# A change to a kernel

A Trainium2 kernel in Tile for eight cores. Each change is traced through the code before it is run; then its result is given, and at the end why.

## The inputs

From the reference program:

~~~python
kernel_name = 'mk_flamingo_gated_d1_seqx_r4_59b707'
~~~

The reference program's inputs, by name, type and shape, before any split over the cores:

~~~text
x: bfloat16 [4, 512, 256]
ctx_1024: bfloat16 [4, 512, 256]
g_xattn: bfloat16 [1]
g_ffn: bfloat16 [1]
L0_xattn_wq: bfloat16 [256, 256]
L0_xattn_bq: bfloat16 [256]
L0_xattn_wk: bfloat16 [256, 256]
L0_xattn_bk: bfloat16 [256]
L0_xattn_wv: bfloat16 [256, 256]
L0_xattn_bv: bfloat16 [256]
L0_ffn_Wq: bfloat16 [256, 256]
L0_ffn_Wk_c: bfloat16 [256, 64]
L0_ffn_Wv_c: bfloat16 [256, 64]
L0_ffn_Wk: bfloat16 [64, 256]
L0_ffn_Wv: bfloat16 [64, 256]
L0_ffn_Wo: bfloat16 [256, 256]
L0_ffn_W_shared_in: bfloat16 [256, 1024]
L0_ffn_W_shared_out: bfloat16 [512, 256]
L0_ffn_W1_shared: bfloat16 [256, 1024]
L0_ffn_W2_experts: bfloat16 [8, 512, 256]
L0_ffn_Wg_gate: bfloat16 [256, 2]
L0_ffn_We_gate: bfloat16 [256, 8]
L0_ffn_group_bias: bfloat16 [2]
L0_ffn_expert_bias: bfloat16 [8]
L0_ffn_norm1_w: bfloat16 [256]
L0_ffn_norm2_w: bfloat16 [256]
~~~

## The kernel

This version passes the check below.

~~~python
import contextlib
import numpy as np
import ml_dtypes
import concourse.bass as bass
import concourse.tile as tile
from concourse.masks import make_identity
from concourse import mybir
from concourse.libnrt import (
    PhysicalAddress,
    get_dma_mask_from_physical,
    logical_to_physical_core_id,
)
from concourse.kernels.custom_comms.operand import DstId, remote_transfer
F32 = mybir.dt.float32
F16 = mybir.dt.float16
BF = mybir.dt.bfloat16
AF = mybir.ActivationFunctionType
OP = mybir.AluOpType
AX = mybir.AxisListType
BATCH = ("core_a", "core_b")
def input_shard_spec():
    return {
        "x": (BATCH, "hbm", None),
        "ctx_1024": (BATCH, None, None),
    }
def _tables():
    ident = np.eye(128)
    mask = np.zeros((128, 4, 128), np.float32)
    for h in range(8):
        mask[h * 16:(h + 1) * 16, h % 4, :] = 1
    p = np.arange(128) % 16
    inv = 1.0 / 10000.0 ** (np.arange(0, 16, 2, dtype=np.float32) / 16)
    ang = np.arange(512, dtype=np.float32)[None, :] * inv[p // 2][:, None].astype(np.float32)
    rope = np.stack([np.cos(ang), np.sin(ang)], 1).reshape(128, 2, 2, 256)
    rope = np.ascontiguousarray(rope.transpose(2, 0, 1, 3)).astype(np.float32)
    return ident, mask, rope
def _engines(mask, n, skip=0):
    es = [e for e in range(16) if mask >> e & 1 and not skip >> e & 1][:n]
    assert len(es) == n
    return sum(1 << e for e in es)
SHIFT1 = 10.0
SHIFT2 = 40.0
SUM_MAX = 1e25
class Kern:
    def __init__(self, tc, ins, outs):
        self.tc, self.nc, self.ins, self.outs = tc, tc.nc, ins, outs
    def load(self):
        nc, ins, cp = self.nc, self.ins, self.cp
        _, mask, rope = _tables()
        t = lambda shape, dt, name: cp.tile(shape, dt, name=name)
        I = lambda k: ins["L0_xattn_" + k]
        Fn = lambda k: ins["L0_ffn_" + k]
        bc = lambda ap, n: ap[:].rearrange("(o n) -> o n", o=1).broadcast_to([128, n])
        rows = lambda ap: ap[:, :].rearrange("(c p) o -> p c o", p=128)
        self.x_bf = t([128, 2, 256], BF, "x_bf")
        nc.sync.dma_start(out=self.x_bf[:], in_=ins["x"][0].rearrange("(c p) d -> p c d", p=128))
        self.wnat = {k: t([128, 2, 256], BF, "n" + k) for k in ("wk", "wq", "wv")}
        nc.scalar.dma_start(out=self.wnat["wk"][:], in_=rows(I("wk")))
        nc.sync.dma_start(out=self.wnat["wq"][:], in_=rows(I("wq")))
        self.ctx = t([128, 4, 256], BF, "ctx")
        nc.sync.dma_start(out=self.ctx[:], in_=ins["ctx_1024"][0].rearrange("(c p) d -> p c d", p=128))
        self.bias = t([128, 3, 256], BF, "bias")
        nc.sync.dma_start(out=self.bias[:, 1, :], in_=bc(I("bk"), 256))
        nc.sync.dma_start(out=self.bias[:, 0, :], in_=bc(I("bq"), 256))
        self.mask = t([128, 4, 128], F16, "mask")
        nc.sync.dma_start(out=self.mask[:], in_=nc.inline_tensor(mask.astype(np.float16), name="hmask")[:])
        nc.sync.dma_start(out=self.wnat["wv"][:], in_=rows(I("wv")))
        nc.sync.dma_start(out=self.bias[:, 2, :], in_=bc(I("bv"), 256))
        self.warm = t([128, 1], F32, "warm")
        nc.vector.memset(self.warm[:], 0.0)
        nc.scalar.activation(self.warm[:], self.warm[:], AF.Exp)
        self.ident = t([128, 128], BF, "ident")
        make_identity(nc, self.ident[:])
        self.identh = t([128, 128], F16, "identh")
        nc.gpsimd.tensor_copy(self.identh[:], self.ident[:])
        self.eps = t([128, 1], F32, "eps")
        nc.vector.memset(self.eps[:], 1e-6)
        self.mhalf = t([128, 2], F32, "mhalf")
        nc.gpsimd.memset(self.mhalf[:], -0.5)
        self.avg = t([128, 1], BF, "avg")
        nc.vector.memset(self.avg[:], 1.0 / 128)
        self.idle = t([128, 512], BF, "idle")
        nc.vector.memset(self.idle[:], 0.0)
        self.keep_warm(6)
        self.one = t([128, 1], BF, "one")
        nc.vector.memset(self.one[:], 1.0)
        self.g = t([128, 2], BF, "g")
        self.tg = t([128, 2], F32, "tg")
    def load_weights(self):
        nc = self.nc
        rows = lambda ap: ap[:, :].rearrange("(c p) o -> p c o", p=128)
        self.Wc = self.cp.tile([128, 2, 128], BF, name="Wc")
        nc.sync.dma_start(out=self.Wc[:, :, 0:64], in_=rows(self.ins["L0_ffn_Wk_c"]))
        nc.sync.dma_start(out=self.Wc[:, :, 64:128], in_=rows(self.ins["L0_ffn_Wv_c"]))
    def load_late(self):
        nc, ins, cp = self.nc, self.ins, self.cp
        rope = _tables()[2]
        t = lambda shape, dt, name: cp.tile(shape, dt, name=name)
        Fn = lambda k: ins["L0_ffn_" + k]
        bc = lambda ap, n: ap[:].rearrange("(o n) -> o n", o=1).broadcast_to([128, n])
        rows = lambda ap: ap[:, :].rearrange("(c p) o -> p c o", p=128)
        self.Wkv = t([128, 256], BF, "Wkv")
        nc.sync.dma_start(out=self.Wkv[0:64, :], in_=Fn("Wk")[:, :])
        nc.sync.dma_start(out=self.Wkv[64:128, :], in_=Fn("Wv")[:, :])
        self.Wq = t([128, 2, 256], BF, "Wq")
        nc.sync.dma_start(out=self.Wq[:], in_=rows(Fn("Wq")))
        self.rope = t([128, 2, 256], F32, "rope")
        half = nc.sync.partition_id() % 2
        rt = nc.inline_tensor(rope, name="ropetab")
        nc.sync.dma_start(out=self.rope[:], in_=rt[bass.ds(half, 1)].rearrange("o p a t -> (o p) a t"))
        self.Wo = t([128, 2, 256], BF, "Wo")
        nc.sync.dma_start(out=self.Wo[:], in_=rows(Fn("Wo")))
        nc.gpsimd.dma_start(out=self.g[:, 0:1], in_=bc(ins["g_xattn"], 1))
        nc.gpsimd.dma_start(out=self.g[:, 1:2], in_=bc(ins["g_ffn"], 1))
        self.n1 = t([128, 256], BF, "n1")
        nc.gpsimd.dma_start(out=self.n1[:], in_=bc(Fn("norm1_w"), 256))
        self.n2 = t([128, 256], BF, "n2")
        nc.gpsimd.dma_start(out=self.n2[:], in_=bc(Fn("norm2_w"), 256))
        self.Wg = t([128, 2, 10], BF, "Wg")
        nc.gpsimd.dma_start(out=self.Wg[:, :, 0:2], in_=rows(Fn("Wg_gate")))
        nc.gpsimd.dma_start(out=self.Wg[:, :, 2:10], in_=rows(Fn("We_gate")))
        self.gb = t([128, 10], BF, "gb")
        nc.gpsimd.dma_start(out=self.gb[:, 0:2], in_=bc(Fn("group_bias"), 2))
        nc.gpsimd.dma_start(out=self.gb[:, 2:10], in_=bc(Fn("expert_bias"), 8))
        self.W1 = t([128, 2, 1024], BF, "W1")
        nc.sync.dma_start(out=self.W1[:], in_=rows(Fn("W1_shared")))
        self.Ws = t([128, 2, 1024], BF, "Ws")
        nc.sync.dma_start(out=self.Ws[:], in_=rows(Fn("W_shared_in")))
        self.Wso = t([128, 4, 256], BF, "Wso")
        nc.sync.dma_start(out=self.Wso[:], in_=rows(Fn("W_shared_out")))
        self.W2 = t([128, 8, 4, 256], BF, "W2")
        for j in range(4):
            nc.sync.dma_start(
                out=self.W2[:, 2 * j:2 * j + 2], in_=Fn("W2_experts")[2 * j:2 * j + 2].rearrange("e (c p) d -> p e c d", p=128))
    def evac(self, eng, dst, src, scale=1.0):
        nc = self.nc
        if eng == "act":
            nc.scalar.activation(dst, src, AF.Copy, scale=scale)
        elif scale == 1.0:
            nc.vector.tensor_copy(dst, src)
        else:
            nc.vector.tensor_scalar(dst, src, scale, None, op0=OP.mult)
    def wtile(self, shape, dt, name):
        return self.wp.tile(shape, dt, name=name, tag="w")
    def stile(self, shape, dt, name):
        return self.scp.tile(shape, dt, name=name, tag="s")
    def ftile(self, shape, dt, name):
        return self.fp.tile(shape, dt, name=name, tag="f")
    def otile(self, shape, dt, name):
        return self.op.tile(shape, dt, name=name, tag="o")
    def transpose2(self, dst, src, eng, ps=None):
        nc = self.nc
        if ps is None:
            ps = self.wtile([128, 2, 128], F16, "tps")
        for c in range(2):
            nc.tensor.transpose(ps[:, c, :], src[:, c * 128:(c + 1) * 128], self.identh[:])
        self.evac(eng, dst, ps[:])
    def qblocks(self, dst, qT, grp):
        src = qT.rearrange("p (o t) -> p o t", o=1).broadcast_to([128, 4, 128])
        self.nc.vector.tensor_tensor(dst[:, grp], src, self.mask[:], op=OP.mult)
    def keep_warm(self, n):
        ps = self.wtile([128, 512], F32, "warm_ps")
        for _ in range(n):
            self.nc.tensor.matmul(ps[:], lhsT=self.idle[:, 0:128], rhs=self.idle[:], start=True, stop=True)
    def pad(self, i, n, cols=512):
        if i not in self.score:
            self.score[i] = self.stile([128, 8, 128], F32, "s_ps")
        for _ in range(n):
            self.nc.tensor.matmul(self.score[i][:, 0:cols // 128, :], lhsT=self.idle[:, 0:128], rhs=self.idle[:, 0:cols],
                                  start=True, stop=True)
    def S(self, i, pad=0):
        nc = self.nc
        qblk, grp, kt, _, _, _, shift = self.steps[i]
        self.pad(i, min(pad, 1), pad)
        s = self.score.pop(i)
        for a in range(2):
            r = slice(64 * a, 64 * a + 64)
            nc.tensor.matmul(s[:, 4 * a:4 * a + 4, :], lhsT=kt()[r], rhs=qblk()[r, grp, :, :], start=True, stop=True)
        p = self.pp.tile([128, 8, 128], BF, name="p_sb")
        self.exp = nc.scalar.activation(p[:], s[:], AF.Exp, bias=-shift).ins
        self.probs[i] = p
    def P(self, i):
        nc = self.nc
        _, grp, _, v, o_ps, first, _ = self.steps[i]
        p = self.probs.pop(i)
        for h in range(8):
            nc.tensor.matmul(o_ps()[:, h, :], lhsT=p[:, h, :], rhs=v()[:, grp * 8 + h, :],
                             start=first and h == 0, stop=True, skip_group_check=True)
    def normalized(self, o, o_ps, grp, slot):
        nc = self.nc
        rc = self.rcs[:, slot, grp * 8:grp * 8 + 8].rearrange("p (h o) -> p h o", o=1)
        nc.vector.reciprocal(rc, o_ps[:, :, 16:17])
        nc.vector.tensor_tensor(o.rearrange("p (h e) -> p h e", h=8), o_ps[:, :, 0:16],
                                rc.broadcast_to([128, 8, 16]), op=OP.mult)
    def start(self):
        tc, nc = self.tc, self.nc
        t = lambda shape, dt, name: self.cp.tile(shape, dt, name=name)
        self.rcs = t([128, 4, 16], F32, "rcs")
        st = t([128, 2, 6], F32, "bst")
        mv = t([128, 2, 2], F32, "bmv")
        rs = t([128, 2], F32, "brs")
        for qt in range(2):
            nc.vector.bn_stats(st[:, qt, :], self.x_bf[:, qt, :])
        for qt in range(2):
            nc.vector.bn_aggr(mv[:, qt, :], st[:, qt, :])
        nc.vector.tensor_scalar(rs[:], mv[:, :, 1], 1e-5, None, op0=OP.add)
        self.pow0 = nc.gpsimd.tensor_tensor(rs[:], rs[:], self.mhalf[:], op=OP.pow).ins
        wT = {}
        wT["wk"] = self.wtrans("wk", self.wtile, "dve")
        wT["wq"] = self.wtrans("wq", self.wtile, "act")
        ctxT = [t([128, 2, 256], BF, "ctxT%d" % i) for i in range(2)]
        xn = [t([128, 256], F16, "xn%d" % i) for i in range(2)]
        xnT = [t([128, 2, 128], F16, "xnT%d" % i) for i in range(2)]
        def context(half):
            ps = self.stile([128, 2, 256], BF, "cps")
            for ic in range(2):
                for c in range(2):
                    nc.tensor.transpose(ps[:, ic, c * 128:(c + 1) * 128],
                                        self.ctx[:, 2 * half + c, ic * 128:(ic + 1) * 128], self.ident[:])
            self.evac("act", ctxT[half][:], ps[:])
        for qt in range(2):
            nc.vector.tensor_scalar(xn[qt][:], self.x_bf[:, qt, :], mv[:, qt, 0:1], rs[:, qt:qt + 1],
                                    op0=OP.subtract, op1=OP.mult)
        context(0)
        self.transpose2(xnT[0][:], xn[0][:], "dve", self.otile([128, 2, 128], F16, "xps"))
        bps = self.wtile([128, 4], F32, "bps")
        bcol = t([128, 4], F32, "bcol")
        for j in range(4):
            nc.tensor.matmul(bps[:, j:j + 1], lhsT=self.bias[:, j // 2, (j % 2) * 128:(j % 2 + 1) * 128], rhs=self.avg[:],
                             start=True, stop=True, skip_group_check=True)
        nc.vector.tensor_copy(bcol[:], bps[:])
        context(1)
        kT = [t([128, 512], F16, "kT%d" % g) for g in range(2)]
        qT = [[t([128, 128], F16, "qT%d%d" % (g, i)) for i in range(2)] for g in range(2)]
        self.qblk = [[t([128, 2, 4, 128], F16, "qblk%d%d" % (a, i)) for i in range(2)] for a in range(2)]
        self.kT1 = kT
        self.v1 = [t([128, 16, 17], BF, "v%d" % c) for c in range(4)]
        for c in range(4):
            nc.gpsimd.memset(self.v1[c][:, :, 16:17], 1.0)
        for qt in range(2):
            nc.gpsimd.memset(self.vv[qt][0][:, :, 16:17], 1.0)
        def queries(grp, qt):
            ps = self.wtile([128, 128], F32, "pq")
            for ic in range(2):
                nc.tensor.matmul(ps[:], lhsT=wT["wq"][:, ic, grp * 128:(grp + 1) * 128], rhs=xnT[qt][:, ic, :],
                                 start=(ic == 0), stop=(ic == 1))
            nc.vector.tensor_scalar(qT[grp][qt][:], ps[:], bcol[:, grp:grp + 1], 0.25, op0=OP.add, op1=OP.mult)
            self.qblocks(self.qblk[0][qt], qT[grp][qt][:], grp)
        def keys(grp, half, eng):
            ps = self.wtile([128, 256], F32, "pk")
            for ic in range(2):
                nc.tensor.matmul(ps[:], lhsT=wT["wk"][:, ic, grp * 128:(grp + 1) * 128], rhs=ctxT[half][:, ic, :],
                                 start=(ic == 0), stop=(ic == 1))
            dst, b = kT[grp][:, half * 256:(half + 1) * 256], bcol[:, 2 + grp:3 + grp]
            if eng == "act":
                nc.scalar.activation(dst, ps[:], AF.Identity, bias=b)
            else:
                nc.vector.tensor_scalar(dst, ps[:], b, None, op0=OP.add)
        def values(c):
            ps = (self.wtile if c >= 2 else self.otile)([128, 256], F32, "pv")
            for ic in range(2):
                nc.tensor.matmul(ps[:], lhsT=ctxT[c // 2][:, ic, (c % 2) * 128:(c % 2 + 1) * 128], rhs=wT["wv"][:, ic, :],
                                 start=(ic == 0), stop=(ic == 1))
            nc.vector.tensor_tensor(self.v1[c][:, :, 0:16], ps[:].rearrange("p (h e) -> p h e", h=16),
                                    self.bias[:, 2, :].rearrange("p (h e) -> p h e", h=16), op=OP.add)
        queries(0, 0)
        keys(0, 0, "act")
        keys(0, 1, "act")
        queries(1, 0)
        ps = self.otile([128, 2, 128], BF, "pwc")
        for ic in range(2):
            nc.tensor.transpose(ps[:, ic, :], self.Wc[:, ic, :], self.ident[:])
        self.WcT = t([128, 2, 128], BF, "WcT")
        self.evac("act", self.WcT[:], ps[:])
        self.S(0)
        self.S(1)
        wT["wv"] = self.wtrans("wv", self.otile, "dve")
        keys(1, 0, "dve")
        keys(1, 1, "dve")
        self.S(2)
        values(0)
        values(1)
        values(2)
        self.S(3)
        self.P(0)
        values(3)
        self.S(4)
        self.P(1)
        self.transpose2(xnT[1][:], xn[1][:], "dve")
        self.S(5, 384)
        queries(0, 1)
        queries(1, 1)
        self.S(6)
        self.P(2)
        self.P(3)
    def wtrans(self, k, pool, eng):
        nc = self.nc
        ps = pool([128, 2, 256], BF, "wps")
        for oc in range(2):
            for ic in range(2):
                nc.tensor.transpose(ps[:, ic, oc * 128:(oc + 1) * 128],
                                    self.wnat[k][:, oc, ic * 128:(ic + 1) * 128], self.ident[:])
        w = self.cp.tile([128, 2, 256], BF, name="T" + k)
        self.evac(eng, w[:], ps[:])
        return w
    def compose(self):
        nc = self.nc
        with self.tc.issue_after(self.exp):
            nc.scalar.activation(self.tg[:], self.g[:], AF.Tanh)
        t = lambda shape, dt, name: self.cp.tile(shape, dt, name=name)
        pair = lambda ap: ap.rearrange("p (a two) -> p a two", two=2)
        self.Wqr = t([128, 2, 2, 256], BF, "Wqr")
        with self.tc.issue_after(self.pow0):
            for ic in range(2):
                nc.gpsimd.tensor_scalar(self.Wqr[:, ic, 0, :], self.Wq[:, ic, :], 0.25, None, op0=OP.mult)
                d, s = pair(self.Wqr[:, ic, 1, :]), pair(self.Wqr[:, ic, 0, :])
                nc.gpsimd.tensor_scalar(d[:, :, 0], s[:, :, 1], -1.0, None, op0=OP.mult)
                nc.gpsimd.tensor_copy(d[:, :, 1], s[:, :, 0])
        self.Wkr = t([128, 2, 2, 256], F16, "Wkr")
        self.Wvf = t([128, 2, 256], F16, "Wvf")
        for ic in range(2):
            ps = self.wtile([128, 256], F32, "pwk")
            nc.tensor.matmul(ps[:], lhsT=self.WcT[0:64, ic, :], rhs=self.Wkv[0:64, :], start=True, stop=True)
            nc.vector.tensor_copy(self.Wkr[:, ic, 0, :], ps[:])
            d, s = pair(self.Wkr[:, ic, 1, :]), pair(self.Wkr[:, ic, 0, :])
            nc.gpsimd.tensor_scalar(d[:, :, 0], s[:, :, 1], -1.0, None, op0=OP.mult)
            nc.gpsimd.tensor_copy(d[:, :, 1], s[:, :, 0])
            ps = self.wtile([128, 256], F32, "pwv")
            nc.tensor.matmul(ps[:], lhsT=self.WcT[64:128, ic, :], rhs=self.Wkv[64:128, :], start=True, stop=True)
            nc.vector.tensor_copy(self.Wvf[:, ic, :], ps[:])
            yield
        self.n2g = t([128, 256], F32, "n2g")
        with self.tc.issue_after(self.pow):
            nc.gpsimd.tensor_scalar(self.n2g[:], self.n2[:], self.tg[:, 1:2], None, op0=OP.mult)
    def middle(self, qt, exchange=True):
        nc, sp = self.nc, self.sp
        ev = "act" if qt else "dve"
        x1 = self.x1[qt]
        st = sp.tile([128, 2, 6], F32, name="cst")
        o = sp.tile([128, 256], F32, name="o_sb")
        for grp in range(2):
            gs = slice(grp * 128, (grp + 1) * 128)
            self.normalized(o[:, gs], self.o1[qt, grp], grp, qt)
            nc.vector.scalar_tensor_tensor(x1[:, gs], o[:, gs], self.tg[:, 0:1], self.x_bf[:, qt, gs], op0=OP.mult, op1=OP.add)
            nc.vector.bn_stats(st[:, grp, :], x1[:, gs])
            if grp == 0:
                yield
        mv = sp.tile([128, 2], F32, name="cmv")
        nc.vector.bn_aggr(mv[:], st[:])
        rs = sp.tile([128, 1], F32, name="crs")
        nc.vector.tensor_scalar(rs[:], mv[:, 1:2], 1e-5, None, op0=OP.add)
        self.pow = nc.gpsimd.tensor_tensor(rs[:], rs[:], self.mhalf[:, 0:1], op=OP.pow).ins
        srch = sp.tile([128, 256], F16, name="srch")
        nc.vector.tensor_scalar(srch[:], x1[:], mv[:, 0:1], rs[:], op0=OP.subtract, op1=OP.mult)
        yield
        srcT = sp.tile([128, 2, 128], F16, name="srcT")
        self.transpose2(srcT[:], srch[:], "dve")
        yield
        rt = self.rope[:, :, qt * 128:(qt + 1) * 128]
        kown, vown = self.kk[qt][0], self.vv[qt][0]
        for g, n in [(0, 2)] if qt == 0 else [(0, 1), (1, 1)]:
            self.rotated(kown, self.Wkr, srcT, rt, g, n)
        yield
        ps = self.wtile([128, 256], F32, "pv2")
        for ic in range(2):
            nc.tensor.matmul(ps[:], lhsT=srcT[:, ic, :], rhs=self.Wvf[:, ic, :], start=(ic == 0), stop=(ic == 1))
        self.evac(ev, vown[:, :, 0:16], ps[:].rearrange("p (h e) -> p h e", h=16))
        if exchange:
            self.send([qt], self.cc.sems[qt])
        yield
        q2T = sp.tile([128, 2, 128], F16, name="q2T")
        self.rotated(q2T, self.Wqr, srcT, rt, 0, 2)
        for grp in range(2):
            self.qblocks(self.qblk[1][qt], q2T[:, grp, :], grp)
        nc.gpsimd.tensor_scalar(self.src[qt][:], x1[:], mv[:, 0:1], rs[:], op0=OP.subtract, op1=OP.mult)
    def rotated(self, dst, w, srcT, rt, g0, n):
        nc = self.nc
        ps = self.wtile([128, n, 2, 128], F32, "prot")
        for g in range(n):
            for a in range(2):
                for ic in range(2):
                    nc.tensor.matmul(ps[:, g, a, :], lhsT=w[:, ic, a, (g0 + g) * 128:(g0 + g + 1) * 128], rhs=srcT[:, ic, :],
                                     start=(ic == 0), stop=(ic == 1), skip_group_check=True)
        m = self.sp.tile([128, n, 2, 128], F16, name="rot%d" % n)
        rt = rt.rearrange("p (o a) t -> p o a t", o=1).broadcast_to([128, n, 2, 128])
        nc.vector.tensor_tensor(m[:], ps[:], rt, op=OP.mult)
        nc.vector.tensor_tensor(dst[:, g0:g0 + n, :], m[:, :, 0, :], m[:, :, 1, :], op=OP.add)
    def arms(self):
        for arm in self.tc.SwitchCoreId([mybir.EngineType.Pool], n=256):
            par = arm.node_id_4 & 1
            phys = [logical_to_physical_core_id(arm.logical - arm.logical % 8 + r, par, trn_type="TRN2") for r in range(8)]
            yield arm, phys, arm.logical % 8
    def send(self, qts, sem):
        cc = self.cc
        for arm, phys, me in self.arms():
            pa = PhysicalAddress.from_phys(phys[me ^ 1])
            mask = get_dma_mask_from_physical(phys[me], phys[me ^ 1])
            to = [DstId(rid=arm.pa.rid, pnc=pa.pnc)]
            m1 = _engines(mask, 8)
            m2 = _engines(mask, 8, m1)
            for qt in qts:
                (kown, koth), (vown, voth) = self.kk[qt], self.vv[qt]
                cc.remote_dma_fused([
                    remote_transfer(dst_ids=to, dma_engine_mask=m1, remote_sem=sem.sem, src=kown[:], dst=koth[:]),
                    remote_transfer(dst_ids=to, dma_engine_mask=m2, remote_sem=sem.sem, src=vown[:], dst=voth[:]),
                ])
        cc.wait_inc(sem, 16 * len(qts), acquire=[a for qt in qts for a in (self.kk[qt][1][:], self.vv[qt][1][:])])
    def rms_scale(self, u, name, eng):
        nc, sp = self.nc, self.sp
        junk = sp.tile([128, 256], BF, name="junk")
        ss = sp.tile([128, 1], F32, name="ss" + name)
        if eng == "act":
            nc.scalar.activation(junk[:], u, AF.Square, scale=1.0 / 16, accum_out=ss[:])
        else:
            nc.vector.scalar_tensor_tensor(junk[:], u, 1.0 / 256, u, op0=OP.mult, op1=OP.mult, accum_out=ss[:])
        rs = sp.tile([128, 1], F32, name="rr" + name)
        nc.vector.tensor_scalar(rs[:], ss[:], 1e-6, None, op0=OP.add)
        nc.gpsimd.tensor_tensor(rs[:], rs[:], self.mhalf[:, 0:1], op=OP.pow)
        return rs
    def behind(self):
        return self.tc.issue_after(self.hold) if self.hold is not None else contextlib.nullcontext()
    def swiglu(self, w, fT, name, pool):
        nc, sp = self.nc, self.sp
        ps = []
        for a in range(2):
            p = (self.wtile if self.fp is None else self.ftile)([128, 4, 128], F32, name + "ab"[a])
            for c in range(4):
                for ic in range(2):
                    nc.tensor.matmul(p[:, c, :], lhsT=w[:, ic, a * 512 + c * 128:a * 512 + (c + 1) * 128],
                                     rhs=fT[:, ic, :], start=(ic == 0), stop=(ic == 1), skip_group_check=True)
            ps.append(p)
            if a == 0:
                th = sp.tile([128, 4, 128], F32, name="th")
                with self.behind():
                    nc.scalar.activation(th[:], ps[0][:], AF.Tanh, scale=0.5)
                yield
        h = sp.tile([128, 4, 128], BF, name="hT" + name)
        u = sp.tile([128, 4, 128], F32, name="su")
        nc.vector.scalar_tensor_tensor(u[:], th[:], 1.0, ps[0][:], op0=OP.add, op1=OP.mult)
        if pool:
            bb = sp.tile([128, 4, 128], F32, name="bb")
            self.half = nc.scalar.activation(bb[:], ps[1][:], AF.Copy, scale=0.5).ins
            nc.gpsimd.tensor_tensor(h[:], u[:], bb[:], op=OP.mult)
        else:
            nc.vector.scalar_tensor_tensor(h[:], u[:], 0.5, ps[1][:], op0=OP.mult, op1=OP.mult)
        return h
    def gates(self, fT, tile):
        nc, sp = self.nc, self.sp
        ps = tile([128, 10], F32, "pg")
        for ic in range(2):
            nc.tensor.matmul(ps[:], lhsT=fT[:, ic, :], rhs=self.Wg[:, ic, :], start=(ic == 0), stop=(ic == 1))
        lg = sp.tile([128, 10], F32, name="lg")
        nc.vector.tensor_tensor(lg[:], ps[:], self.gb[:], op=OP.add)
        yield
        ng = sp.tile([128, 1], F32, name="ng")
        nc.vector.tensor_reduce(ng[:], lg[:, 0:2], axis=AX.X, op=OP.max, negate=True)
        pen = sp.tile([128, 2], F32, name="pen")
        nc.vector.tensor_scalar(pen[:, 0:1], lg[:, 0:1], lg[:, 1:2], -1e30, op0=OP.is_lt, op1=OP.mult)
        nc.vector.tensor_scalar(pen[:, 1:2], lg[:, 0:1], lg[:, 1:2], -1e30, op0=OP.is_ge, op1=OP.mult)
        eg = sp.tile([128, 2], F32, name="eg")
        sg = sp.tile([128, 1], F32, name="sg")
        with self.behind():
            nc.scalar.activation(eg[:], lg[:, 0:2], AF.Exp, bias=ng[:], accum_out=sg[:])
        le = sp.tile([128, 2, 4], F32, name="le")
        nc.vector.tensor_tensor(le[:], lg[:, 2:10].rearrange("p (a b) -> p a b", a=2),
                                pen[:].rearrange("p (a o) -> p a o", o=1).broadcast_to([128, 2, 4]), op=OP.add)
        lef = le[:].rearrange("p a b -> p (a b)")
        yield
        m8 = sp.tile([128, 8], F32, name="m8")
        nc.vector.max(m8[:], lef)
        yield
        ne = sp.tile([128, 1], F32, name="ne")
        nc.vector.tensor_scalar(ne[:], m8[:, 0:1], -1.0, None, op0=OP.mult)
        nc.vector.memset(m8[:, 2:8], 3e38)
        ee = sp.tile([128, 8], F32, name="ee")
        se = sp.tile([128, 1], F32, name="se")
        with self.behind():
            self.gate = nc.scalar.activation(ee[:], lef, AF.Exp, bias=ne[:], accum_out=se[:]).ins
        rep = sp.tile([128, 8], F32, name="rep")
        nc.vector.match_replace(out=rep[:], in_to_replace=m8[:], in_values=lef, imm_value=3.3e38)
        yield
        den = sp.tile([128, 1], F32, name="den")
        nc.vector.tensor_tensor(den[:], sg[:], se[:], op=OP.mult)
        nc.vector.reciprocal(den[:], den[:])
        keep = sp.tile([128, 8], F32, name="keep")
        nc.vector.scalar_tensor_tensor(keep[:], rep[:], 3.2e38, ee[:], op0=OP.is_ge, op1=OP.mult)
        yield
        w = sp.tile([128, 8], F32, name="wexp")
        nc.vector.tensor_scalar(w[:], keep[:], den[:], None, op0=OP.mult)
        self.wexp = w
    def ffn(self, qt):
        nc, sp = self.nc, self.sp
        ev = "act" if qt else "dve"
        tile = self.wtile
        sa = sp.tile([128, 256], F16, name="sa")
        for grp in range(2):
            self.normalized(sa[:, grp * 128:(grp + 1) * 128], self.o2[qt, grp], grp, 2 + qt)
            yield
        saT = sp.tile([128, 2, 128], F16, name="saT")
        self.transpose2(saT[:], sa[:], "dve", tile([128, 2, 128], F16, "tps"))
        yield
        ps = tile([128, 256], F32, "po")
        for ic in range(2):
            nc.tensor.matmul(ps[:], lhsT=saT[:, ic, :], rhs=self.Wo[:, ic, :], start=(ic == 0), stop=(ic == 1))
        u = sp.tile([128, 256], F32, name="u1")
        nc.vector.tensor_tensor(u[:], ps[:], self.src[qt][:], op=OP.add)
        yield
        rs = self.rms_scale(u[:], "a", ev)
        f = sp.tile([128, 256], F16, name="f16")
        nc.vector.scalar_tensor_tensor(f[:], u[:], rs[:], self.n1[:], op0=OP.mult, op1=OP.mult)
        fT = sp.tile([128, 2, 128], F16, name="fT")
        self.transpose2(fT[:], f[:], ev, tile([128, 2, 128], F16, "tps"))
        yield
        half = self.swiglu(self.W1, fT, "h1", False)
        next(half)
        for _ in self.gates(fT, tile):
            pass
        w = self.wexp
        yield
        h = yield from half
        yield
        acc = sp.tile([128, 256], F32, name="acc")
        expert = lambda ep, e0, n: [nc.tensor.matmul(ep, lhsT=h[:, c, :], rhs=self.W2[:, e0:e0 + n, c, :],
                                                     start=(c == 0), stop=(c == 3)) for c in range(4)]
        ys = []
        def pairs():
            for b in range(3):
                ep = self.ftile([128, 2, 256], F32, "pe")[:, :, :]
                expert(ep, 2 * b, 2)
                for j in range(2):
                    e = 2 * b + j
                    if b != 2:
                        y = sp.tile([128, 256], F16, name="ye%d" % e)
                        nc.scalar.activation(y[:], ep[:, j, :], AF.Copy, scale=w[:, e:e + 1])
                        ys.append(y)
                    elif j == 0:
                        nc.vector.tensor_scalar(acc[:], ep[:, j, :], w[:, e:e + 1], None, op0=OP.mult)
                    else:
                        nc.vector.scalar_tensor_tensor(acc[:], ep[:, j, :], w[:, e:e + 1], acc[:], op0=OP.mult, op1=OP.add)
                yield
        sh = yield from self.swiglu(self.Ws, fT, "h2", True)
        if qt == 1:
            dm = sp.tile([128, 1], F32, name="dm")
            with self.tc.issue_after(self.half), self.tc.issue_after(self.gate):
                nc.scalar.activation(dm[:], self.eps[:], AF.Sqrt)
        yield
        yield from pairs()
        ps = self.otile([128, 256], F32, "psh")
        nc.tensor.matmul(ps[:], lhsT=self.identh[:], rhs=f[:], start=True, stop=False)
        for c in range(4):
            nc.tensor.matmul(ps[:], lhsT=sh[:, c, :], rhs=self.Wso[:, c, :], start=False, stop=False)
        for i, y in enumerate(ys):
            nc.tensor.matmul(ps[:], lhsT=self.identh[:], rhs=y[:], start=False, stop=(i == 3))
        e6 = self.ftile([128, 256], F32, "pe")[:, :]
        expert(e6, 6, 1)
        nc.vector.tensor_tensor(acc[:], ps[:], acc[:], op=OP.add)
        nc.vector.scalar_tensor_tensor(acc[:], e6, w[:, 6:7], acc[:], op0=OP.mult, op1=OP.add)
        yield
        e7 = self.ftile([128, 256], F32, "pe")[:, :]
        expert(e7, 7, 1)
        nc.vector.scalar_tensor_tensor(acc[:], e7, w[:, 7:8], acc[:], op0=OP.mult, op1=OP.add)
        if qt == 0:
            rs = self.rms_scale(acc[:], "b", "dve")
        else:
            ss = sp.tile([128, 1], F32, name="ssb1")
            junk = sp.tile([128, 256], BF, name="junk")
            nc.scalar.activation(junk[:], acc[:], AF.Square, scale=1.0 / 16, accum_out=ss[:])
            sq = sp.tile([128, 1], F32, name="sqb")
            nc.scalar.activation(sq[:], ss[:], AF.Sqrt, bias=self.eps[:])
            rs = sp.tile([128, 1], F32, name="rsb")
            nc.vector.reciprocal(rs[:], sq[:])
        z = sp.tile([128, 256], F32, name="z")
        nc.vector.tensor_tensor(z[:], acc[:], self.n2g[:], op=OP.mult)
        nc.vector.scalar_tensor_tensor(self.yout[qt][:], z[:], rs[:], self.x1[qt][:], op0=OP.mult, op1=OP.add)
    def collect(self, qt, sem, every):
        cc = self.cc
        for arm, phys, me in self.arms():
            pa = PhysicalAddress.from_phys(phys[0])
            mask = _engines(get_dma_mask_from_physical(phys[me], phys[0]), 8)
            cc.remote_dma(every[:, me], self.yout[qt][:], remote_sem=sem, pid=pa.pnc,
                          routing_id=arm.pa.rid, dma_engine_mask=mask)
            if me == 0:
                cc.wait_inc(sem, 64, acquire=[every[:]])
    def store(self, every, eng):
        nc, tc = self.nc, self.tc
        out = self.outs[0][:, :, :].rearrange("a b d -> (a b d)").rearrange("(r c p d) -> c p r d", r=8, c=2, p=128)
        with tc.If(nc.partition_id() == 0):
            for qt in range(2):
                eng.dma_start(out=out[qt], in_=every[qt][:])
    def check_sums(self):
        nc, cc = self.nc, self.cc
        t = lambda shape, dt, name: self.cp.tile(shape, dt, name=name)
        rcs = self.rcs[:].rearrange("p a b -> p (a b)")
        ok = t([128, 64], F32, "ok")
        nc.vector.tensor_scalar(ok[:], rcs, 1.0 / SUM_MAX, None, op0=OP.is_ge)
        both = t([128, 64], F32, "okboth")
        cnt = t([128, 1], F32, "okcnt")
        nc.vector.scalar_tensor_tensor(both[:], rcs, SUM_MAX, ok[:], op0=OP.is_le, op1=OP.mult, accum_out=cnt[:])
        cntb = t([128, 1], BF, "okcntb")
        nc.vector.tensor_copy(cntb[:], cnt[:])
        ps = self.wtile([1, 1], F32, "okps")
        nc.tensor.matmul(ps[:], lhsT=cntb[:], rhs=self.one[:], start=True, stop=True)
        mine = t([1, 16], F32, "okmine")
        nc.vector.tensor_copy(mine[:], ps[:].broadcast_to([1, 16]))
        cc.remote_dma_broadcast_einops(self.okall[:], mine[:], remote_sem=cc.sems[4], repeat="R p f -> S p R f")
    def redo_if_unsafe(self):
        nc, tc, cc = self.nc, self.tc, self.cc
        t = lambda shape, dt, name: self.cp.tile(shape, dt, name=name)
        cc.wait_inc(cc.sems[4], 16, acquire=[self.okall[:]])
        tot = t([1, 1], F32, "oktot")
        nc.vector.tensor_reduce(tot[:], self.okall[:, :, 0], axis=AX.X, op=OP.add)
        bad = t([1, 1], mybir.dt.int32, "bad")
        nc.vector.tensor_scalar(bad[:], tot[:], 8 * 128 * 64 - 0.5, None, op0=OP.is_lt)
        rv = nc.values_load(bad[0:1, 0:1], min_val=0, max_val=1)
        with tc.If(rv > 0):
            self.redo()
    def attend_exact(self, qblk, kts, vts):
        nc, sp = self.nc, self.sp
        o_ps = [self.otile([128, 8, 17], F32, "o_ps") for _ in range(2)]
        for h in range(16):
            s = self.ftile([128, 512], F32, "sx")
            for j, kt in enumerate(kts):
                r = slice(h % 8 // 4 * 64, h % 8 // 4 * 64 + 64)
                nc.tensor.matmul(s[:, j * 128:(j + 1) * 128], lhsT=qblk[r, h // 8, h % 4, :],
                                 rhs=kt[h // 8][r], start=(j == 0), stop=(j == 3), skip_group_check=True)
            mx = sp.tile([128, 1], F32, name="mx")
            nc.vector.tensor_reduce(mx[:], s[:], axis=AX.X, op=OP.max, negate=True)
            p = sp.tile([128, 512], BF, name="px")
            nc.scalar.activation(p[:], s[:], AF.Exp, bias=mx[:])
            pt = self.wtile([128, 4, 128], BF, "ptx")
            for j in range(4):
                nc.tensor.transpose(pt[:, j, :], p[:, j * 128:(j + 1) * 128], self.ident[:])
            ptb = sp.tile([128, 4, 128], BF, name="ptx_sb")
            nc.vector.tensor_copy(ptb[:], pt[:])
            for j in range(4):
                nc.tensor.matmul(o_ps[h // 8][:, h % 8, :], lhsT=ptb[:, j, :], rhs=vts[j][:, h, :],
                                 start=(j == 0), stop=(j == 3), skip_group_check=True)
        return o_ps
    def redo(self):
        cc = self.cc
        chunk = lambda g, c: self.kT1[g][:, c * 128:(c + 1) * 128]
        for qt in range(2):
            self.o1[qt, 0], self.o1[qt, 1] = self.attend_exact(self.qblk[0][qt], [[chunk(g, c) for g in range(2)] for c in range(4)], self.v1)
            for _ in self.middle(qt, False):
                pass
        self.send([0, 1], cc.sems[5])
        kts = [[self.kk[q][o][:, g, :] for g in range(2)] for o in range(2) for q in range(2)]
        vts = [self.vv[q][o] for o in range(2) for q in range(2)]
        for qt in range(2):
            self.o2[qt, 0], self.o2[qt, 1] = self.attend_exact(self.qblk[1][qt], kts, vts)
            for _ in self.ffn(qt):
                pass
        for qt in range(2):
            self.collect(qt, cc.sems[6 + qt], self.every[2 + qt])
        self.store(self.every[2:4], self.nc.gpsimd)
    def run(self):
        nc = self.nc
        t = lambda shape, dt, name: self.cp.tile(shape, dt, name=name)
        self.x1 = [t([128, 256], F32, "x1_%d" % i) for i in range(2)]
        self.src = [t([128, 256], F32, "src%d" % i) for i in range(2)]
        self.hold = None
        self.o1, self.o2, self.probs, self.score, self.steps = {}, {}, {}, {}, []
        def acc(store, *key):
            def get():
                if key not in store:
                    store[key] = self.otile([128, 8, 17], F32, "o_ps")
                return store[key]
            return get
        for qt in range(2):
            for grp in range(2):
                for c in range(4):
                    self.steps.append((lambda qt=qt: self.qblk[0][qt], grp,
                                       lambda grp=grp, c=c: self.kT1[grp][:, c * 128:(c + 1) * 128],
                                       lambda c=c: self.v1[c], acc(self.o1, qt, grp), c == 0, SHIFT1))
        order = [[(kq, oth, grp) for kq in range(2) for oth in range(2) for grp in range(2)],
                 [(kq, oth, grp) for grp in range(2) for kq in range(2) for oth in range(2)]]
        for qt in range(2):
            for kq, oth, grp in order[qt]:
                self.steps.append((lambda qt=qt: self.qblk[1][qt], grp,
                                   lambda kq=kq, oth=oth, grp=grp: self.kk[kq][oth][:, grp, :],
                                   lambda kq=kq, oth=oth: self.vv[kq][oth], acc(self.o2, qt, grp),
                                   (kq, oth) == (0, 0), SHIFT2))
        self.spool = self.tc.psum_pool(name="sps", bufs=2)
        self.scp = self.spool.__enter__()
        E = mybir.EngineType
        S, P = self.S, self.P
        with self.tc.manual_schedule(engines={E.Activation, E.DVE, E.PE, E.Pool, E.SP}):
            self.load()
            self.load_weights()
            self.start()
            self.load_late()
        with self.tc.manual_schedule(engines={E.PE}):
            m = [self.middle(0), self.middle(1)]
            comp = self.compose()
            f = [self.ffn(0), self.ffn(1)]
            def go(g, n=1):
                for _ in range(n):
                    next(g, None)
            extras = {
                7: [(m[0], 1)], 9: [(m[0], 1)],
                11: [(m[0], 1)], 12: [(m[0], 1)], 13: [(m[0], 1)], 14: [(m[0], 1)], 15: [(m[1], 1)],
                17: [(m[1], 1)], 24: [(f[0], 1)], 25: [(f[0], 2)], 26: [(f[0], 1)], 29: [(f[0], 1), (f[1], 1)],
            }
            pads = {i: 384 for i in [10, 15, 16, 18, 22, 23, 24, 27, 28, 30]}
            early = [9, 17, 25, 29]
            for i in range(7, 32):
                if i in early:
                    P(i - 2)
                if i == 7:
                    go(comp)
                if i != 21:
                    S(i, pads.get(i, 0))
                if i == 7:
                    P(4)
                if i == 8:
                    go(comp)
                if i not in early + [20, 21]:
                    P(i - 2)
                for g, n in extras.get(i, []):
                    go(g, n)
                if i == 19:
                    P(18)
                    go(m[1])
                    self.pad(20, 1)
                    go(m[1])
                    P(19)
                    go(m[1])
                if i == 20:
                    S(21)
                    go(m[1])
                    go(comp)
            self.hold = self.exp
            go(f[0], 2)
            self.hold = None
            P(30)
            P(31)
            go(f[1])
            self.spool.__exit__(None, None, None)
            with self.tc.psum_pool(name="fps", bufs=4) as self.fp:
                for j, (k, n) in enumerate([(0, 2), (1, 1), (0, 1), (1, 1), (0, 2), (1, 1), (0, 1), (1, 2), (0, 1), (1, 2),
                                            (1, 20)]):
                    go(f[k], n)
                    if j == 5:
                        self.check_sums()
                for qt in range(2):
                    self.collect(qt, self.cc.sems[2 + qt], self.every[qt])
                self.store(self.every[0:2], nc.sync)
        with self.tc.psum_pool(name="xps", bufs=4) as self.fp:
            self.redo_if_unsafe()
def kernel(tc, ins, outs):
    nc = tc.nc
    k = Kern(tc, ins, outs)
    with (
        tc.sbuf_pool(name="const", bufs=1) as k.cp,
        tc.sbuf_pool(name="work", bufs=2) as k.sp,
        tc.sbuf_pool(name="probs", bufs=6) as k.pp,
        tc.psum_pool(name="wps", bufs=2) as k.wp,
        tc.psum_pool(name="ops", bufs=2) as k.op,
    ):
        k.fp = None
        t = lambda shape, dt, name: k.cp.tile(shape, dt, name=name)
        k.kk = [[t([128, 2, 128], F16, "k%d%d" % (i, a)) for a in range(2)] for i in range(2)]
        k.vv = [[t([128, 16, 17], BF, "vv%d%d" % (i, a)) for a in range(2)] for i in range(2)]
        k.every = [t([128, 8, 256], BF, "every%d" % i) for i in range(4)]
        k.yout = [t([128, 256], BF, "yout%d" % i) for i in range(2)]
        k.okall = t([1, 8, 16], F32, "okall")
        shared = [k.okall[:], *[a[:] for a in k.every], *[k.kk[i][1][:] for i in range(2)], *[k.vv[i][1][:] for i in range(2)]]
        with tc.collective(replica_groups=[list(range(8))], shared_outs=shared, sems=8) as k.cc:
            k.run()
~~~

## The check

Each version is built for the chip and then run in the instruction-level simulator with its race detector on. The run must end, and the outputs must be finite and agree with the reference within bounds. A version can fail by a data race, a semaphore race, a deadlock, NaN or inf, wrong values, a read of memory that it has not written, or a refusal by the build. The simulator fills memory that was never written with NaN and refuses most reads of bytes that still belong to an earlier tile. Tile gives a tile its slot at its first write; tiles of one tag take their slots in the order in which the code first writes them, while other ready work may be reordered; a deadlock over slots is found when the kernel is built.

## Change 1, to the kernel above

~~~diff
--- before.py
+++ after.py
@@ -155,9 +155,9 @@
         for c in range(2):
             nc.tensor.transpose(ps[:, c, :], src[:, c * 128:(c + 1) * 128], self.identh[:])
         self.evac(eng, dst, ps[:])
-    def qblocks(self, dst, qT, grp):
+    def qblocks(self, dst, qT, grp, eng=None):
         src = qT.rearrange("p (o t) -> p o t", o=1).broadcast_to([128, 4, 128])
-        self.nc.vector.tensor_tensor(dst[:, grp], src, self.mask[:], op=OP.mult)
+        (eng or self.nc.vector).tensor_tensor(dst[:, grp], src, self.mask[:], op=OP.mult)
     def keep_warm(self, n):
         ps = self.wtile([128, 512], F32, "warm_ps")
         for _ in range(n):
@@ -245,7 +245,7 @@
                 nc.tensor.matmul(ps[:], lhsT=wT["wq"][:, ic, grp * 128:(grp + 1) * 128], rhs=xnT[qt][:, ic, :],
                                  start=(ic == 0), stop=(ic == 1))
             nc.vector.tensor_scalar(qT[grp][qt][:], ps[:], bcol[:, grp:grp + 1], 0.25, op0=OP.add, op1=OP.mult)
-            self.qblocks(self.qblk[0][qt], qT[grp][qt][:], grp)
+            self.qblocks(self.qblk[0][qt], qT[grp][qt][:], grp, nc.gpsimd if (grp, qt) == (1, 1) else None)
         def keys(grp, half, eng):
             ps = self.wtile([128, 256], F32, "pk")
             for ic in range(2):
@@ -361,17 +361,22 @@
         for g, n in [(0, 2)] if qt == 0 else [(0, 1), (1, 1)]:
             self.rotated(kown, self.Wkr, srcT, rt, g, n)
         yield
-        ps = self.wtile([128, 256], F32, "pv2")
-        for ic in range(2):
-            nc.tensor.matmul(ps[:], lhsT=srcT[:, ic, :], rhs=self.Wvf[:, ic, :], start=(ic == 0), stop=(ic == 1))
-        self.evac(ev, vown[:, :, 0:16], ps[:].rearrange("p (h e) -> p h e", h=16))
-        if exchange:
-            self.send([qt], self.cc.sems[qt])
-        yield
-        q2T = sp.tile([128, 2, 128], F16, name="q2T")
-        self.rotated(q2T, self.Wqr, srcT, rt, 0, 2)
-        for grp in range(2):
-            self.qblocks(self.qblk[1][qt], q2T[:, grp, :], grp)
+        def values():
+            ps = self.wtile([128, 256], F32, "pv2")
+            for ic in range(2):
+                nc.tensor.matmul(ps[:], lhsT=srcT[:, ic, :], rhs=self.Wvf[:, ic, :], start=(ic == 0), stop=(ic == 1))
+            self.evac(ev, vown[:, :, 0:16], ps[:].rearrange("p (h e) -> p h e", h=16))
+            if exchange:
+                self.send([qt], self.cc.sems[qt])
+        def queries():
+            q2T = sp.tile([128, 2, 128], F16, name="q2T")
+            self.rotated(q2T, self.Wqr, srcT, rt, 0, 2)
+            for grp in range(2):
+                self.qblocks(self.qblk[1][qt], q2T[:, grp, :], grp)
+        first, second = (queries, values) if qt == 0 else (values, queries)
+        first()
+        yield
+        second()
         nc.gpsimd.tensor_scalar(self.src[qt][:], x1[:], mv[:, 0:1], rs[:], op0=OP.subtract, op1=OP.mult)
     def rotated(self, dst, w, srcT, rt, g0, n):
         nc = self.nc
@@ -433,7 +438,7 @@
                 th = sp.tile([128, 4, 128], F32, name="th")
                 with self.behind():
                     nc.scalar.activation(th[:], ps[0][:], AF.Tanh, scale=0.5)
-                yield
+            yield
         h = sp.tile([128, 4, 128], BF, name="hT" + name)
         u = sp.tile([128, 4, 128], F32, name="su")
         nc.vector.scalar_tensor_tensor(u[:], th[:], 1.0, ps[0][:], op0=OP.add, op1=OP.mult)
@@ -511,13 +516,11 @@
         fT = sp.tile([128, 2, 128], F16, name="fT")
         self.transpose2(fT[:], f[:], ev, tile([128, 2, 128], F16, "tps"))
         yield
-        half = self.swiglu(self.W1, fT, "h1", False)
-        next(half)
+        h = yield from self.swiglu(self.W1, fT, "h1", False)
+        yield
         for _ in self.gates(fT, tile):
             pass
         w = self.wexp
-        yield
-        h = yield from half
         yield
         acc = sp.tile([128, 256], F32, name="acc")
         expert = lambda ep, e0, n: [nc.tensor.matmul(ep, lhsT=h[:, c, :], rhs=self.W2[:, e0:e0 + n, c, :],
@@ -698,10 +701,10 @@
                     next(g, None)
             extras = {
                 7: [(m[0], 1)], 9: [(m[0], 1)],
-                11: [(m[0], 1)], 12: [(m[0], 1)], 13: [(m[0], 1)], 14: [(m[0], 1)], 15: [(m[1], 1)],
+                12: [(m[0], 1)], 13: [(m[0], 1)], 14: [(m[0], 1)], 15: [(m[0], 1)], 16: [(m[0], 1), (m[1], 1)],
                 17: [(m[1], 1)], 24: [(f[0], 1)], 25: [(f[0], 2)], 26: [(f[0], 1)], 29: [(f[0], 1), (f[1], 1)],
             }
-            pads = {i: 384 for i in [10, 15, 16, 18, 22, 23, 24, 27, 28, 30]}
+            pads = {i: 384 for i in [10, 11, 12, 16, 18, 22, 23, 24, 27, 28, 30]}
             early = [9, 17, 25, 29]
             for i in range(7, 32):
                 if i in early:
@@ -731,17 +734,18 @@
                     go(comp)
             self.hold = self.exp
             go(f[0], 2)
-            self.hold = None
             P(30)
             P(31)
             go(f[1])
+            go(f[0], 2)
+            self.hold = None
             self.spool.__exit__(None, None, None)
             with self.tc.psum_pool(name="fps", bufs=4) as self.fp:
-                for j, (k, n) in enumerate([(0, 2), (1, 1), (0, 1), (1, 1), (0, 2), (1, 1), (0, 1), (1, 2), (0, 1), (1, 2),
-                                            (1, 20)]):
+                for k, n in [(0, 2), (1, 1), (0, 2), (1, 1), (0, 2), (1, 1)]:
                     go(f[k], n)
-                    if j == 5:
-                        self.check_sums()
+                self.check_sums()
+                for k, n in [(0, 1), (1, 4), (0, 1), (1, 20)]:
+                    go(f[k], n)
                 for qt in range(2):
                     self.collect(qt, self.cc.sems[2 + qt], self.every[qt])
                 self.store(self.every[0:2], nc.sync)
~~~

### Trace

1. The hunks, in order.
 - `qblocks` gains `eng`.
 - `queries(1,1)` in `start` sends its mask product to `nc.gpsimd`, writing `qblk[0][1][:, 1]`.
 - `middle` wraps the value and query parts in closures. For qt 0 queries come first, then values and `send`. Touched: tag "w", `rot2`, `q2T`, `vv[0][0]`, `sems[0]`.
 - `swiglu` yields after both halves.
 - `ffn` finishes the W1 swiglu before `gates`.
 - `extras` and `pads` move.
 - After the loop, two more f[0] trips run under `hold`.
 - The tail order is new, and `check_sums` sits between two loops.

2. Is the new Pool operand set legal? `dst[:, grp]` is [128,4,128] F16, `src` is `qT[1][1]` with a zero-step middle dim, and `mask` is F16. All lie in SBUF; the Trainium skill's PSUM page bars GpSimd only from PSUM. The op is an ordinary `mult`.
 In the manual Pool order it follows `pow0`, the `make_identity` work and the memsets, and precedes the `load_late` DMAs. It needs qT from DVE, which needs PE's `queries(1, 1)`, which needs `xnT[1]` and `wT["wq"]`. None of these needs a later Pool instruction. `g` and the other late loads are first read in `compose`, traced afterwards. No cycle forms.

3. Who reads the Pool result? S(12) to S(15), on PE, through the tracked tile `qblk[0][1]`; `redo` also reads it on PE. No Pool instruction reads it, so the unordered Q7 cores do not matter here. Tile orders PE behind Pool.

4. `middle` has five yields, so six segments: s1 grp 0; s2 grp 1 and `srch`; s3 transpose; s4 own keys; s5 first; s6 second and `src`. m[0] now gets trips at 7, 9, 12, 13, 14, 15 and 16, which is seven. The seventh meets an exhausted generator, and `next(g, None)` returns None. It is harmless.

5. Are qt 0's products written before they are read?
 - S(16) at i=16 reads `kk[0][0]` (s4, i=13) and `qblk[1][0]` (s5, i=14).
 - P(16) at i=18 reads `vv[0][0]` (s6, i=15); its ones column was set in `start`.
 - S(18) at i=18 reads `kk[0][1]`, acquired by the `wait_inc` at i=15.
 All producers are traced earlier. `Wqr`, used at 14, comes from `compose` at i=7.

6. Can the later send hang the cores? Each core's send needs s4 and s6, both on PE before S(18), the first consumer of received data. Peers run the same order, so neither waits on something the other issues after its wait. The count is still 16 on `sems[0]` for qt 0. The engine internals of `wait_inc` are not printed; the send-then-wait order is unchanged.

7. m[1]: trips at 16, 17, three at 19, one at 20, six in all. s1 reads `o1[1,0]`, finished by P(11) at i=13. s2 reads `o1[1,1]`, finished by P(15), early at i=17 and before the extras.
 Tag "o" has two slots:
 - `o1[1,0]` is first written by P(8) at 10, after m[0] s1 at 7.
 - `o1[1,1]` by P(12) at 14, after s2 at 9.
 - `o2[0,0]` by P(16) at 18, after m[1] s1 at 16.
 - `o2[0,1]` by P(17) at 19, after s2 at 17.
 Moving s1 from 15 to 16 still leaves two trips, so PE never waits for a reader traced behind it.

8. Closures: `ps` and `q2T` are local; `srcT`, `rt`, `ev`, `vown` and `exchange` are bound before the calls. `middle` remains a generator. m[0] writes `rot2` twice and m[1] once, over two buffers released by DVE adds. In `redo`, both parts still run.

9. Pads at 11 and 12: `pad` writes `s[:, 0:3, :]` with start=True, then S writes `[:, 0:4]` and `[:, 4:8]` with start=True. Idle data is overwritten before the exp. Both writers are PE, in issue order.

10. f[0] segments now: y1, y2 normalise; y3 transpose; y4 Wo; y5 `fT`; y6 W1 a=0; y7 W1 a=1; y8 h; y9 gates; y10, y11 Ws; y12 `sh`; y13 to y15 pairs; y16 psh and e6; end. Loop trips give 1+2+1+1 = 5, then 2 (y7), 2 (y9), 2, 2, 2 (y15), 1 (y16), 1 (end). f[1]: one at 29, one after P(31), three singles (y5), 4 (y9), 20 (end). Both finish before `collect`.

11. Do the two "w" slots deadlock? `fp` is None at y6 and y7, so h1a and h1b take both slots. PE then runs P(30) and P(31), which use "o". `pg` in gates needs h1a released: its readers are the tanh, held behind `self.exp` of S(31), and the `u` product. S(31) was issued before y6, so the exp needs no later PE work. DVE's h then frees h1b. f[1]'s y2 takes no "w" tile.

12. Does keeping `hold` longer make a cycle? It adds only edges from S(31)'s exp to the gate exps. That exp's probs slot is one of six, and P(25) is long past.

13. Tag "f", four slots, in PE order: h2a, h2b, pe0, pe1, pe2, e6, f[1] h1a, h1b, e7. Freeing operations are `u`, `bb`, the `ye` copies and `acc`, all fed by earlier PE work and f[0]'s own `w`. `psh` takes "o" after both o2[1] tiles are normalised. All four `ys` exist by y15, so stop lands at i == 3.

14. Shared attributes: `w = self.wexp` follows the full gates loop inside one trip, so f[1] cannot replace it in between. At f[1]'s `dm`, `self.half` and `self.gate` are f[1]'s own. `check_sums` runs with f[1] at y5, so all four `rcs` slots are written; `okps` is a "w" tile after f[1]'s `tps`, which its evacuation frees.

15. sp tags `th`, `su`, `junk`, `m8` have two buffers: f[1]'s h1 `th` reuses f[0]'s h1 buffer, already consumed by `u`. Pool swap: sps held 2 × 4 KiB, four banks; fps takes four after the exit.

16. Weighing: no step leaves an open fault. The riskiest new access is the pair h1a and h1b holding both "w" slots across P(30) and P(31); with S(31) already issued, their readers need no later PE work. The version is expected to pass.

Verdict before the run: it passes the check (chance of passing: 88 in 100).

### Result

The version passed the check.

## Why change 1 passed

A near version read memory that it had not written, or went out of bounds:

~~~text
concourse.bass_interp.WorkerFailure: Worker process crashed during simulation: 1 (exit code 1), 2 (exit code 1), 5 (exit code 1), 6 (exit code 1), 7 (exit code 1), 8 (exit code 1)
Worker 1 raised RuntimeError: Attempt to read data for sbuf tensor src1_130 (id: 24) accessed memory that's uninitialized
(The other workers' errors are in this exception's `raised`, and on stderr.)
~~~

From that version to this one:

~~~diff
--- before.py
+++ after.py
@@ -374,7 +374,8 @@
             for grp in range(2):
                 self.qblocks(self.qblk[1][qt], q2T[:, grp, :], grp)
-        for part in [queries, values] if qt == 0 else [values, queries]:
-            part()
-            yield
+        first, second = (queries, values) if qt == 0 else (values, queries)
+        first()
+        yield
+        second()
         nc.gpsimd.tensor_scalar(self.src[qt][:], x1[:], mv[:, 0:1], rs[:], op0=OP.subtract, op1=OP.mult)
     def rotated(self, dst, w, srcT, rt, g0, n):
~~~

`src[1]` was the easiest thing to lose. Its only write outside `redo`, `nc.gpsimd.tensor_scalar(self.src[qt][:], ...)`, ends `middle`. With `first()`, one `yield`, `second()`, the generator has five yields and six segments, and that write shares the sixth with `second()`. `m[1]` gets exactly six trips: 16, 17, three at 19, one at 20. So `src[1]` is written before `ffn(1)` adds it into `u`.

The near version ran `part()` and `yield` for both parts: six yields, seven segments, with the write alone in the seventh. `m[0]` still reached it, with seven trips (7, 9, 12 to 16). `m[1]` stopped at its sixth yield, so that write was never traced. The message's uninitialized `src1_130` is `src[1]`; the message names no instruction, but `nc.vector.tensor_tensor(u[:], ps[:], self.src[qt][:], op=OP.add)` is the only line of the code that reads `self.src`.

The deciding rule comes from the code: a segment is emitted only if its generator is resumed that often, `next(g, None)` hides a surplus trip, and nothing checks that a generator was run to its end. The message shows the outcome. The kernel before the change also had five yields and six trips for each `middle`.

On a chip. No chip run of this version is shown, and a pass in the simulator leaves that open.

The trace in hindsight. Steps 4 and 7 decided it: five yields, six segments, and "six in all" trips for `m[1]`. The trace did not say outright that `src[1]` hangs on the sixth trip.

Step 2, "`g` and the other late loads are first read in `compose`": false for several; `rope` is first read in `middle`, and `n1`, `Wg`, `gb` and `W1` in `ffn` or `gates`. All are traced later, so the conclusion stands.

Step 12, "It adds only edges": against the earlier kernel it adds none, since `gates` already ran inside `go(f[0], 2)` under `hold`.

Step 6 left `wait_inc` open: by default it holds no engine, and later accesses to the acquired buffers wait. The pass settles that the slots of steps 11 and 13 do not deadlock, which is checked when the kernel is built.

To carry over. When a change reorders parts of a generator driven by fixed `next(g, None)` trips, recount yields against trips for each instance separately. Check that the last segment's writes are emitted before their first reader.
